# A change to a kernel

A Trainium2 kernel in raw Bass. Each change is traced through the code before it is run; then its result is given, and at the end why.

## The inputs

From the reference program:

~~~python
kernel_name = 'mk_metaformer_d1_conv_nhwc128_321da1'
~~~

The reference program's inputs, by name, type and shape:

~~~text
x: float32 [16, 128, 128, 128]
L0_conv_wq: float32 [128, 128]
L0_conv_bq: float32 [128]
L0_conv_wk: float32 [128, 128]
L0_conv_bk: float32 [128]
L0_conv_wv: float32 [128, 128]
L0_conv_bv: float32 [128]
L0_conv_wo: float32 [128, 128]
L0_conv_bo: float32 [128]
L0_conv_gamma: float32 [128]
L0_conv_beta: float32 [128]
L0_ffn_gate_w: float32 [64, 128]
L0_ffn_gate_b: float32 [64]
L0_ffn_weight1: float32 [64, 129, 512]
L0_ffn_weight2: float32 [64, 513, 128]
~~~

## The kernel

This version passes the check below. Parts that the changes do not touch are left out, as marked.

~~~python
from contextlib import ExitStack
import concourse.bass as bass
from concourse import mybir
F32 = mybir.dt.float32
U32 = mybir.dt.uint32
ALU = mybir.AluOpType
ACT = mybir.ActivationFunctionType
AX = mybir.AxisListType.X
P = 128
W = 128
TI = 4
NI = P // TI
IC = 4
NK = NI // IC
TC = TI * IC
CW = TC * W
IW = TI * W
XR = 4
NO = 3
HEADS = 8
E = 64
K = 8
EPS_C, EPS_O, EPS_T = 1e-6, 1e-5, 1e-5
SI = 8
NS = NI // SI
# ... lines 26 to 38 stand in the diff
    HW = x.shape[2] * x.shape[3]
    SCALE = float(HW) ** -0.5
    LOOP0, LOOPS = 4, (NB - 4) // 2
    LAST = NB + 3
    assert LAST * NI > S_FIN + (NB - 1) * NI and LAST * NI > NB * NI + S_POOL + STEP * (NB - 1)
    x_v = x.rearrange("b c h w -> c b (h w)")
    out_v = out.rearrange("b c h w -> c b (h w)")
    rows_v = out.rearrange("b c h w -> (b c h) w")
    with ExitStack() as ctx:
        def sb(name, shape, dt=F32):
            return ctx.enter_context(nc.sbuf_tensor(name, shape, dt))
        def bank(name):
            return ctx.enter_context(nc.psum_tensor(name, [P, 512], F32))
        def sem(name):
            return ctx.enter_context(nc.semaphore(name))
# ... lines 54 to 91 stand in the diff
        pos = sb("pos", [P, 2 * NS * K])
        hot = sb("hot", [P, K, 2 * NS * K])
        tok8 = sb("tok8", [P, K]); e8 = sb("e8", [P, K]); eL = sb("eL", [P, 2, NS])
        sm = sb("sm", [P, 2 + 2 * NS])
        top8 = sb("top8", [P, K])
        TV = sb("TV", [P, NB * 4])
        TK = sb("TK", [P, NB * 4])
# ... lines 99 to 114 left out
        EQ = place(0, NB, 4, P)
        D = place(0, 2, 4, P)
        first = place(0, 2, 4, P)
        before = place(0, P)
        fold = place(0, E)
        FW = place(0, 2, 4, E)
# ... lines 121 to 131 left out
        V = place(1, 2, 4, W)
        CS = 4
        C = place(1, CS, 4, W)
        WR = 8
        wring = place(1, WR, 2 * HID)
# ... lines 137 to 153 stand in the diff
        s_rows = [sem(f"s_rows{i}") for i in range(4)]; s_sc = [sem(f"s_sc{i}") for i in range(CS)]
        s_w = [sem(f"s_w{i}") for i in range(WR)]
        tnames = ("rowf idx diag row eq fst nf idxs rbn rvar rln rr wv cen fw pmm p_done "
                  "bt btc h hb ht o ot xt v cmm c").split()
        R_ = {n: sem("r_" + n) for n in tnames}
        def val(b):
            c, it = b
            return c if it is None else it * 2 + c
        def cnt(b, per, extra):
            c, it = b
            base = c * per + extra
            return base if it is None else it * (2 * per) + base
        def item(b, t, lag, per=1):
            c, it = b
            off, i = divmod(t - lag, NI)
# ... lines 169 to 174 stand in the diff
            return n if it is None and rest == 0 and 0 <= n < NB else None
        def wait(eng, s, value):
            if not (isinstance(value, int) and value <= 0):
                eng.wait_ge(s, value)
        def dma_uses(b, extra=0):
            c, it = b
            base = 16 * (c // 2 + 1 + extra)
            return base if it is None else it * 16 + base
        def bodies(eng, body):
            for c in range(LOOP0):
                body((c, None))
            with eng.Fori(0, LOOPS) as it:
                body((LOOP0, it))
                body((LOOP0 + 1, it))
            for c in range(NB, LAST):
                body((c, None))
        def chunk(b, k):
            return U[:, b[0] % 2, k, :]
        def utile(b, i, j):
            o = (i % IC) * IW + j * W
            return U[:, b[0] % 2, i // IC, o:o + W]
        def pair(ap, n):
            return ap[:, 2 * n * W:(2 * n + 2) * W].rearrange("p (h w) -> p w h", h=2)
        NCONST = 16 * 11
# ... lines 199 to 206 stand in the diff
            sp.dma_start(bet[:, :], beta.rearrange("(a n) -> a n", a=1).to_broadcast([P, W])).then_inc(s_const, 16)
            sp.dma_start(gwn[:, 0, :], gate_w).then_inc(s_const, 16)
            for g in range(2):
                sp.dma_start(gb2[g * E:(g + 1) * E, :], gate_b.rearrange("(e a) -> e a", a=1)).then_inc(s_const, 16)
            def body(b):
# ... lines 212 to 218 stand in the diff
                    if r := item(b, t, L_STORE, IC):
                        a, k = r
                        n = a[0] % 2 * NK + k
                        wait(sp, s_acc[n], dma_uses(a))
                        bv = val(a)
# ... lines 224 to 230 stand in the diff
            sp.dma_start(b1s, w1[:, W, :]).then_inc(s_bias, 16)
            sp.dma_start(b2s, w2[:, HID, :]).then_inc(s_bias, 16)
            def weights(e, n, s, first):
                if not first:
# ... lines 235 to 243 left out
            for q in range(CS):
                sp.wait_ge(s_sc[q], 64 * (NB // CS))
        @block.gpsimd
        def _(pool):
            gp = nc.gpsimd
# ... lines 249 to 254 stand in the diff
            hd = P // HEADS
            mv = mask[:, :].rearrange("p (h d) -> p h d", d=hd)
            gp.affine_select(out=mv, in_=mv, compare_op=ALU.is_ge, fill=-1e30, base=0,
                             pattern=[[-hd, HEADS], [0, hd]], channel_multiplier=1).then_inc(s_iota, 1)
            for g in range(2):
                pv = pick[:, g, :].rearrange("p (r e) -> p r e", r=2)
                gp.affine_select(out=pv, in_=pv, compare_op=ALU.not_equal, fill=1.0, base=-g * E,
                                 pattern=[[0, 2], [-1, E]], channel_multiplier=1).then_inc(s_iota, 1)
            pool.wait_ge(s_iota, 7)
            gp.affine_select(out=mv, in_=mv, compare_op=ALU.is_ge, fill=-1e30, base=hd - 1,
                             pattern=[[hd, HEADS], [0, hd]], channel_multiplier=-1).then_inc(s_iota, 1)
# ... lines 266 to 279 stand in the diff
                    gp.memset(before, 1.0).then_inc(s_prep, 1)
                    gp.memset(allone, 1.0).then_inc(s_prep, 1)
                    gp.iota(boff, pattern=[[HW, NB]], base=0, channel_multiplier=0,
                            allow_small_or_imprecise_dtypes=True).then_inc(s_prep, 1)
                    pool.wait_ge(s_prep, 3)
                    gp.affine_select(out=before, in_=before, compare_op=ALU.is_gt, fill=0.0,
                                     base=0, pattern=[[-1, P]], channel_multiplier=1).then_inc(s_prep, 1)
                pool.wait_ge(R_["idx"], n + 1)
                wait(pool, R_["rbn"], n - 3)
                for j in range(4):
                    gp.indirect_dma_start(out=R[:, n, j, :], out_offset=None, in_=rows_v,
                                          in_offset=bass.IndirectOffsetOnAxis(ap=idx[:, n, j:j + 1], axis=0),
# ... lines 292 to 323 stand in the diff
            for g in range(0, NB, CS):
                for j in range(4):
                    for n in range(g, g + CS):
                        q = n % CS
# ... lines 328 to 331 left out
                        gp.indirect_dma_start(out=rows_v,
                                              out_offset=bass.IndirectOffsetOnAxis(ap=idxs[:, n, j:j + 1], axis=0),
                                              in_=C[:, q, j, :], in_offset=None,
                                              bounds_check=NB * P * P - 1, oob_is_err=False,
                                              compute_op=ALU.add).then_inc(s_sc[q], 16)
        @block.scalar
# ... lines 338 to 343 stand in the diff
                        a, i = r
                        act.wait_ge(S["tru"], cnt(a, NI, i + 1))
                        wait(act, S["gram"], cnt(a, NI, i - 1))
                        sc.activation(UT[:, i % 2, :], T0[:, :], ACT.Copy).then_inc(S["ut_ready"], 1)
# ... lines 348 to 388 stand in the diff
                        act.wait_ge(S["seg_nm"], cnt(a, NS, s + 1))
                        sc.activation(LTS[:, s % 2, :], LTS[:, s % 2, :], ACT.Exp, bias=NM[:, a[0] % 2, s:s + 1],
                                      accum_out=CD[:, a[0] % 2, 2 * NS * K + s:2 * NS * K + s + 1]).then_inc(S["seg_exp"], 1)
                    if (r := item(b, t, S_ATT, NI)):
                        a, _ = r
# ... lines 394 to 396 left out
                    if (r := item(b, t, S_TEXP, NI)):
                        a, _ = r
# ... lines 399 to 415 left out
            for n in range(NB):
                act.wait_ge(R_["cmm"], n + 1)
                wait(act, s_sc[n % CS], n // CS * 64)
                sc.activation(C[:, n % CS, :, :].rearrange("p j w -> p (j w)"), O[n % 2][:, :], ACT.Copy).then_inc(R_["c"], 1)
        @block.tensor
        def _(pe):
# ... lines 422 to 443 stand in the diff
                        pe.wait_ge(S["ut_ready"], cnt(a, NI, i + 1))
                        if i == 0:
# ... lines 446 to 459 stand in the diff
                        pe.wait_ge(S["seg_exp"], cnt(a, NS, NS))
                        c, it = a
                        pe.wait_ge(S["mt_ready"], cnt(a, 1, 2 if it is not None else min(2, NB - c)))
                        n = 2 * NS * K + NS
# ... lines 464 to 478 stand in the diff
                        pe.wait_ge(S["a1s"], cnt(a, 1, 1))
                        te.matmul(MB[:, 0:P], wT[:, 0, :], A1s[:, :], start=True, stop=False)
                        te.matmul(MB[:, 0:P], bqk[:, 0, :], hbk[:, :], start=False, stop=True).then_inc(S["att"], 1)
                    if (r := item(b, t, S_WP, NI)):
                        a, _ = r
                        pe.wait_ge(S["p_ready"], cnt(a, 1, 1))
                        te.matmul(MB[:, 0:P], At[:, :], wT[:, 2, :], start=True, stop=True).then_inc(S["wp"], 1)
# ... lines 486 to 529 stand in the diff
                        te.matmul((G, O[2])[n % 2][:, :], allone, D[:, n % 2, :, :].rearrange("p j w -> p (j w)"),
                                  start=True, stop=True).then_inc(R_["row"], 1)
                    if (n := late(b, t, S_POOL + 1)) is not None:
                        pe.wait_ge(R_["fw"], n + 1)
                        wait(pe, R_["p_done"], n - 1)
                        for j in range(4):
                            last = te.matmul(O[n % 2][:, 0:E], R[:, n, j, :], FW[:, n % 2, j, :], start=(j == 0), stop=(j == 3))
# ... lines 537 to 545 left out
            def hidden(n, s, uses):
                pe.wait_ge(s_w[s], uses)
                for c in range(HC):
                    last = te.matmul((G, O[2])[s % 2][:, c * NB:(c + 1) * NB], wring[:, s, c * P:(c + 1) * P],
                                     PT[:, bass.ds(n, 1), :], start=True, stop=True)
                last.then_inc(R_["h"], 1)
            def output(n, s):
                pe.wait_ge(R_["ht"], n + 1)
                wait(pe, R_["ot"], n - 1)
                for c in range(HC):
                    last = te.matmul((T0, T1)[s % 2][:, 0:NB], wring[:, s, HID + c * P:HID + (c + 1) * P],
# ... lines 557 to 571 left out
            for n in range(NB):
# ... lines 573 to 577 left out
                for j in range(4):
                    last = te.matmul(O[n % 2][:, j * P:(j + 1) * P], EQ[:, n, j, :], V[:, n % 2, j, :], start=True, stop=True)
                last.then_inc(R_["cmm"], 1)
        @block.vector
        def _(dve):
# ... lines 583 to 590 left out
            link(ve.tensor_reduce(gws[:, 0:1], gwn[:, 0, :], AX, ALU.add))
            link(ve.tensor_scalar(gws[:, 1:2], gws[:, 0:1], 1.0 / W, None, ALU.mult))
            ve.tensor_scalar(gwn[:, 1, :], gwn[:, 0, :], gws[:, 1:2], None, ALU.subtract).then_inc(s_setup, 1)
# ... lines 594 to 623 stand in the diff
                        n = 2 * NS * K + NS
                        mv = MB[:, 0:2 * n].rearrange("p (g n) -> p g n", g=2)
                        ve.tensor_copy(XV[:, :, :], mv[:, :, 0:NS * K])
                        ve.tensor_copy(XT[:, :, :], mv[:, :, NS * K:2 * NS * K])
                        ve.tensor_copy(XS[:, :, :], mv[:, :, 2 * NS * K:n]).then_inc(S["crossed"], 1)
# ... lines 629 to 636 left out
                        dve.wait_ge(S["t1"], cnt(a, 4, 2))
                        ve.tensor_copy(tpf[:, :], tp[:, :]).then_inc(S["t1"], 1)
                        dve.wait_ge(S["t1"], cnt(a, 4, 3))
# ... lines 640 to 650 stand in the diff
                        ve.tensor_copy(A1s[:, :], MB[:, 0:P]).then_inc(S["a1s"], 1)
                    if (r := item(b, t, S_ATT, NI)):
                        a, _ = r
                        dve.wait_ge(S["att"], cnt(a, 1, 1))
                        ve.scalar_tensor_tensor(At[:, :], MB[:, 0:P], SCALE, mask[:, :], ALU.mult, ALU.add).then_inc(S["att_s"], 1)
                        dve.wait_ge(S["att_s"], cnt(a, 1, 1))
                        ve.tensor_reduce(mx[:, 0:1], At[:, :], AX, ALU.max, negate=True).then_inc(S["nmx"], 1)
                    if (r := item(b, t, S_ATT + 1, NI)):
                        a, _ = r
# ... lines 660 to 662 left out
                        ve.tensor_scalar(At[:, :], At[:, :], mx[:, 2:3], None, ALU.mult).then_inc(S["p_ready"], 1)
                    if (r := item(b, t, S_WP, NI)):
                        a, _ = r
                        dve.wait_ge(S["wp"], cnt(a, 1, 1))
                        ve.tensor_copy(WPs[:, :], MB[:, 0:P]).then_inc(S["wps"], 1)
                    if (r := item(b, t, S_MT, NI)):
# ... lines 669 to 681 stand in the diff
                        if i % IC == 0:
# ... lines 683 to 719 stand in the diff
                        ve.max(CD[:, q, s * K:(s + 1) * K], LTS[:, s % 2, :]).then_inc(S["seg_v"], 1)
                    if (r := item(b, t, L_MAXI, SI)):
                        a, s = r
# ... lines 723 to 726 left out
                        ve.tensor_scalar(NM[:, q, s:s + 1], CD[:, q, s * K:s * K + 1], -1.0, None, ALU.mult).then_inc(S["seg_nm"], 1)
                    if (r := item(b, t, S_CAND, NI)):
                        a, _ = r
# ... lines 730 to 740 stand in the diff
                        M = 2 * NS * K
                        dve.wait_ge(S["t1"], cnt(a, 4, 4))
                        xt = XT[:, :, :].rearrange("p g n -> p (g n)").unsqueeze(1).to_broadcast([P, K, M])
# ... lines 744 to 746 left out
                    if (r := item(b, t, S_FIN, NI)):
                        a, _ = r
# ... lines 749 to 756 left out
                        bv = val(a)
                        for g in range(2):
                            h = slice(g * E, (g + 1) * E)
                            ve.tensor_scalar(TV[h, bass.ds(bv * 4, 4)], e8[h, g * 4:g * 4 + 4], sm[h, 1:2], None, ALU.mult)
                            last = ve.tensor_copy(TK[h, bass.ds(bv * 4, 4)], tok8[h, g * 4:g * 4 + 4])
# ... lines 762 to 770 left out
                    if (n := late(b, t, S_POOL)) is not None:
# ... lines 772 to 775 left out
                        for m in range(2):
                            last = ve.bn_stats(stR[:, q, 2 * m:2 * m + 2, :].rearrange("p n s -> p (n s)"),
# ... lines 778 to 784 left out
                        ve.tensor_tensor(wvb[:, q, :], TV[:, n * 4:n * 4 + 4], rR[:, q, :], ALU.mult).then_inc(R_["wv"], 1)
# ... lines 786 to 848 left out
~~~

## The check

Each version is built for the chip and then run in the instruction-level simulator with its race detector on. The run must end, and the outputs must be finite and agree with the reference within bounds. A version can fail by a data race, a semaphore race, a deadlock, NaN or inf, wrong values, a read of memory that it has not written, or a refusal by the build. The simulator fills memory that was never written with NaN and refuses most reads of bytes that still belong to an earlier tile.

## Change 1, to the kernel above

~~~diff
--- before.py
+++ after.py
@@ -26,13 +26,13 @@
 SW = SI * TI // 2 * P
 HID = 512
 HC = HID // P
-L_LOAD, L_BNA, L_STA, L_U, L_TRU, L_UT, L_GRAM = 0, 6, 10, 11, 17, 18, 19
-S_MUT, S_G, S_A1, S_ATT, S_WP, S_MT = 49, 51, 52, 53, 55, 56
-L_MY, L_BNO, L_N, L_GB = 57, 58, 59, 60
-L_BNZ, L_STZ, L_STORE = 67, 71, 66
-L_TRZ, L_ZT, L_LOG, L_SC, L_TR2, L_LTE = 70, 71, 72, 73, 73, 74
-L_MAX, L_MAXI, L_EXP = 82, 86, 87
-S_CAND, S_CROSS, S_TOP, S_TEXP, S_FIN = 111, 112, 112, 114, 115
+L_LOAD, L_BNA, L_RA, L_NMU, L_U, L_TRU, L_UT, L_GRAM = 0, 6, 10, 11, 12, 14, 15, 16
+S_G, S_A1, S_ATT, S_WP, S_MT = 48, 50, 51, 53, 54
+L_MY, L_BNO, L_RO, L_Y, L_BETA, L_ACC = 55, 56, 57, 59, 60, 64
+L_BNZ, L_STORE, L_RZ, L_ZN = 67, 67, 71, 72
+L_TRZ, L_ZT, L_LOG, L_LTE = 73, 74, 75, 76
+L_MAX, L_MAXI, L_EXP = 85, 87, 88
+S_CAND, S_CROSS, S_TOP, S_TEXP, S_FIN = 112, 113, 114, 115, 116
 S_GATH, S_POOL, STEP = 70, 72, 1
 def program(nc, x, wq, bq, wk, bk, wv, wo, gamma, beta, gate_w, gate_b, w1, w2, out):
     NB = x.shape[0]
@@ -54,38 +54,38 @@
         U = sb("U", [P, 2, NK, CW])
         xa = sb("xa", [P, XR, CW])
         UT = sb("UT", [P, 2, IW])
-        zT = sb("zT", [P, 2, IW])
-        Ls = sb("Ls", [P, 2, TI * E])
+        zT = sb("zT", [P, 3, IW])
+        zn = sb("zn", [P, 2, IW])
         LTS = sb("LTS", [P, 2, SW])
         ident = sb("ident", [P, P])
         pick = sb("pick", [P, 2, P])
         gam = sb("gam", [P, W])
         bet = sb("bet", [P, W])
         mask = sb("mask", [P, P])
-        nat = sb("nat", [P, 4, P])
+        wvn = sb("wvn", [P, P])
         wT = sb("wT", [P, 3, P])
         bqk = sb("bqk", [1, 2, P])
         hbk = sb("hbk", [1, P])
         gwn = LTS[0:E, 0, 0:2 * W].rearrange("p (n w) -> p n w", n=2)
+        nat = LTS[:, 1, 0:3 * P].rearrange("p (n f) -> p n f", n=3)
         gws = sb("gws", [E, 2])
         gwT = sb("gwT", [P, E])
         gb2 = sb("gb2", [P, 1])
         stA = sb("stA", [P, 2, TC, 3])
-        vA = sb("vA", [P, TC]); sA = sb("sA", [P, TC]); rA = sb("rA", [P, 2, TC])
-        MU = sb("MU", [P, 2, P])
-        MUT = sb("MUT", [P, 2, P])
-        Gs = sb("Gs", [P, P]); A1s = sb("A1s", [P, P]); At = sb("At", [P, P])
-        WPs = sb("WPs", [P, P])
+        sA = sb("sA", [P, TC]); rA = sb("rA", [P, 2, TC]); nA = sb("nA", [P, 2, TC])
+        eps = sb("eps", [P, 3])
+        Gs = sb("Gs", [P, P]); A1s = sb("A1s", [P, P])
+        At, WPs = Gs, A1s
         mx = sb("mx", [P, 3])
         MT = sb("MT", [P, 2, P])
-        stO = sb("stO", [P, 2, TI, 3])
-        vO = sb("vO", [P, 2, TI]); sO = sb("sO", [P, 2, TI]); rO = sb("rO", [P, 2, TI]); mO = sb("mO", [P, 2, TI])
+        stO = sb("stO", [P, 2, 2 * TI, 3])
+        sO = sb("sO", [P, 2 * TI]); rO = sb("rO", [P, 2, 2 * TI])
         stZ = sb("stZ", [P, 2, TC, 3])
-        vZ = sb("vZ", [P, TC]); sZ = sb("sZ", [P, TC]); rZ = sb("rZ", [P, 2, TC])
+        sZ = sb("sZ", [P, TC]); rZ = sb("rZ", [P, 2, TC])
         CD = sb("CD", [P, 2, 2 * NS * K + NS])
         CI = sb("CI", [P, 2, NS * K], U32)
         NM = sb("NM", [P, 2, NS])
-        ci = sb("ci", [P, 2, NS * K], U32)
+        ci = sb("ci", [P, 3, NS * K], U32)
         soff = sb("soff", [P, NS * K])
         XV = sb("XV", [P, 2, NS * K]); XT = sb("XT", [P, 2, NS * K]); XS = sb("XS", [P, 2, NS])
         tv = sb("tv", [P, K]); tp = sb("tp", [P, K], U32); tpf = sb("tpf", [P, K]); ng = sb("ng", [P, 1])
@@ -137,17 +137,16 @@
         R = xa[:, :, :].rearrange("p a (b j w) -> p (a b) j w", j=4, w=W)
         w1v = w1.rearrange("e d h -> d e h")
         w2v = w2[:, 0:HID, :].rearrange("e (c p) o -> p e c o", p=P)
-        T0, T1, G, LM, LT = (bank(n) for n in ("T0", "T1", "G", "LM", "LT"))
+        T0, T1, G, MB, LT = (bank(n) for n in ("T0", "T1", "G", "MB", "LT"))
         O = [bank(f"O{i}") for i in range(NO)]
-        L, MB = LM[:, 0:TI * E], LM[:, TI * E:512]
-        s_const = sem("s_const"); s_iota = sem("s_iota"); s_setup = sem("s_setup"); s_wtp = sem("s_wtp"); s_wtc = sem("s_wtc")
+        s_const = sem("s_const"); s_iota = sem("s_iota"); s_eps = sem("s_eps"); s_setup = sem("s_setup"); s_wtp = sem("s_wtp"); s_wtc = sem("s_wtc")
         s_x = [sem(f"s_x{i}") for i in range(XR)]
         s_acc = [sem(f"s_acc{i}") for i in range(2 * NK)]
         s_store = [sem(f"s_store{i}") for i in range(2 * NK)]
         s_setup_dve = sem("s_setup_dve")
-        names = ("a_bn a_var a_ln a_rstd a_mu u_ready tru ut_ready gram mut muts g g_copied a1 a1s att att_s "
-                 "nmx pexp prs p_ready wp wps mt mt_ready my o_bn o_var o_ln o_r o_rs n_done pool_g gb "
-                 "z_bn z_var z_ln z_r trz zt_ready lg l_scaled tr2 lt_done seg_v seg_i seg_nm seg_exp "
+        names = ("a_bn a_ln a_rstd a_nmu u_ready tru ut_ready gram g_copied a1 a1s att att_s "
+                 "nmx pexp prs p_ready wp wps mt mt_ready my o_bn o_ln o_r scaled y gb "
+                 "z_bn z_ln z_r zn trz zt_ready lg lt_done seg_v seg_i seg_nm seg_exp "
                  "tick c1 cand cross crossed t1 t2 texp fin").split()
         S = {n: sem("s_" + n) for n in names}
         s_tail = sem("s_tail"); s_prep = sem("s_prep"); s_bias = sem("s_bias")
@@ -169,6 +168,9 @@
             if it is None and not 0 <= c + off < NB:
                 return None
             return ((c + off, it), i // per) if i % per == 0 else None
+        def pair_of(b, t, lag):
+            r = item(b, t, lag)
+            return (r[0], r[1] // 2) if r and r[1] % 2 == 1 else None
         def late(b, t, start):
             c, it = b
             n, rest = divmod((c - NB) * NI + t - start, STEP)
@@ -199,8 +201,9 @@
         block = ctx.enter_context(nc.Block())
         @block.sync
         def _(sp):
-            for i, w in enumerate((wq, wk, wv, wo)):
+            for i, w in enumerate((wq, wk, wo)):
                 sp.dma_start(nat[:, i, :], w).then_inc(s_const, 16)
+            sp.dma_start(wvn[:, :], wv).then_inc(s_const, 16)
             sp.dma_start(bqk[:, 0, :], bq.rearrange("(a n) -> a n", a=1)).then_inc(s_const, 16)
             sp.dma_start(bqk[:, 1, :], bk.rearrange("(a n) -> a n", a=1)).then_inc(s_const, 16)
             sp.dma_start(gam[:, :], gamma.rearrange("(a n) -> a n", a=1).to_broadcast([P, W])).then_inc(s_const, 16)
@@ -212,7 +215,7 @@
                 for t in range(NI):
                     if r := item(b, t, L_LOAD, IC):
                         a, k = r
-                        wait(sp, S["u_ready"], cnt(a, NK, k - XR + 1))
+                        wait(sp, S["u_ready"], cnt(a, NI, IC * (k - XR + 1)))
                         bv = val(a)
                         sp.dma_start(xa[:, k % XR:k % XR + 1, :],
                                      x_v[:, bass.ds(bv, 1), k * CW:(k + 1) * CW]).then_inc(s_x[k % XR], 16)
@@ -224,7 +227,7 @@
                         sp.dma_start(out_v[:, bass.ds(bv, 1), k * CW:(k + 1) * CW],
                                      U[:, a[0] % 2, k:k + 1, :]).then_inc(s_store[n], 16)
             bodies(sp, body)
-            sp.wait_ge(S["trz"], NB * NI)
+            sp.wait_ge(S["zn"], NB * NI)
             for n in range(2 * NK):
                 sp.wait_ge(s_store[n], 16 * (NB // 2))
             sp.sem_inc(s_tail, 1)
@@ -249,6 +252,8 @@
             gp.memset(ident[:, :], 0.0).then_inc(s_iota, 1)
             gp.memset(mask[:, :], 0.0).then_inc(s_iota, 1)
             gp.memset(pick[:, :, :], 0.0).then_inc(s_iota, 1)
+            for n, e in enumerate((EPS_C, EPS_O, EPS_T)):
+                gp.memset(eps[:, n:n + 1], e).then_inc(s_eps, 1)
             pool.wait_ge(s_iota, 3)
             gp.affine_select(out=ident[:, :], in_=ident[:, :], compare_op=ALU.not_equal, fill=1.0, base=0,
                              pattern=[[-1, P]], channel_multiplier=1).then_inc(s_iota, 1)
@@ -266,14 +271,16 @@
             for g in range(2):
                 pool.wait_ge(s_iota, 8 + g)
                 gp.iota(soff[g * E:(g + 1) * E, :].rearrange("p (s k) -> p s k", k=K),
-                        pattern=[[2 * SI * TI // 2, NS], [0, K]], base=g, channel_multiplier=0,
+                        pattern=[[SI * TI, NS], [0, K]], base=g * TI, channel_multiplier=0,
                         allow_small_or_imprecise_dtypes=True).then_inc(s_iota, 1)
             pool.wait_ge(s_iota, 10)
             gp.iota(pos[:, :], pattern=[[1, 2 * NS * K]], base=0, channel_multiplier=0,
                     allow_small_or_imprecise_dtypes=True).then_inc(s_iota, 1)
             pool.wait_ge(s_const, NCONST)
-            gam_b = gam[:, :].unsqueeze(1).to_broadcast([P, 2 * TI, W])
-            bet_b = bet[:, :].unsqueeze(1).to_broadcast([P, 2 * TI, W])
+            bet_b = bet[:, :].unsqueeze(1).to_broadcast([P, TI, W])
+            def rows(a, i):
+                o = i % IC * IW
+                return chunk(a, i // IC)[:, o:o + IW].rearrange("p (h w) -> p h w", w=W)
             def gather(n):
                 if n == 0:
                     pool.wait_ge(s_tail, 1)
@@ -292,32 +299,39 @@
                                           ).then_inc(s_rows[n % 4], 16)
             def body(b):
                 for t in range(NI):
-                    if r := item(b, t, L_U, IC):
+                    if r := item(b, t, L_NMU, IC):
                         a, k = r
                         pool.wait_ge(S["a_rstd"], cnt(a, NK, k + 1))
-                        wait(pool, S["trz"], cnt(a, NI, IC * k + IC - 2 * NI))
-                        wait(pool, s_store[a[0] % 2 * NK + k], dma_uses(a, -1))
-                        gp.tensor_tensor(chunk(a, k).rearrange("p (h w) -> p h w", w=W),
-                                         xa[:, k % XR, :].rearrange("p (h w) -> p h w", w=W),
-                                         rA[:, k % 2, :].unsqueeze(2).to_broadcast([P, TC, W]),
-                                         ALU.mult).then_inc(S["u_ready"], 1)
-                    if r := item(b, t, L_GB):
-                        a, i = r
-                        if i % 2 == 1:
-                            p = i // 2
-                            pool.wait_ge(S["n_done"], cnt(a, NI, i + 1))
-                            o = p % 2 * 2 * IW
-                            v = chunk(a, i // IC)[:, o:o + 2 * IW].rearrange("p (h w) -> p h w", w=W)
-                            gp.tensor_tensor(v, v, gam_b, ALU.mult).then_inc(S["pool_g"], 1)
-                            pool.wait_ge(S["pool_g"], cnt(a, NI // 2, p + 1))
-                            gp.tensor_tensor(v, v, bet_b, ALU.add).then_inc(S["gb"], 1)
-                            if p % 2 == 1:
-                                k = i // IC
-                                pool.wait_ge(S["gb"], cnt(a, NI // 2, p + 1))
-                                bv = val(a)
-                                gp.dma_start(U[:, a[0] % 2, k:k + 1, :],
-                                             x_v[:, bass.ds(bv, 1), k * CW:(k + 1) * CW],
-                                             accum_op=ALU.add).then_inc(s_acc[a[0] % 2 * NK + k], 16)
+                        wait(pool, S["u_ready"], cnt(a, NI, IC * (k - 1)))
+                        gp.tensor_tensor(nA[:, k % 2, :], stA[:, k % 2, :, 1], rA[:, k % 2, :], ALU.mult).then_inc(S["a_nmu"], 1)
+                        pool.wait_ge(S["a_nmu"], cnt(a, 2 * NK, 2 * k + 1))
+                        gp.tensor_scalar(nA[:, k % 2, :], nA[:, k % 2, :], -1.0, None, ALU.mult).then_inc(S["a_nmu"], 1)
+                    if r := item(b, t, L_BETA):
+                        a, i = r
+                        pool.wait_ge(S["y"], cnt(a, NI, i + 1))
+                        gp.tensor_tensor(rows(a, i), rows(a, i), bet_b, ALU.add).then_inc(S["gb"], 1)
+                    if r := item(b, t, L_Y):
+                        a, i = r
+                        pool.wait_ge(S["scaled"], cnt(a, NI, i + 1))
+                        pool.wait_ge(S["o_r"], cnt(a, NI // 2, i // 2 + 1))
+                        gp.tensor_tensor(rows(a, i), rows(a, i),
+                                         rO[:, i // 2 % 2, i % 2 * TI:(i % 2 + 1) * TI].unsqueeze(2).to_broadcast([P, TI, W]),
+                                         ALU.mult).then_inc(S["y"], 1)
+                    if r := item(b, t, L_ACC, IC):
+                        a, k = r
+                        pool.wait_ge(S["gb"], cnt(a, NI, IC * k + IC))
+                        bv = val(a)
+                        gp.dma_start(U[:, a[0] % 2, k:k + 1, :],
+                                     x_v[:, bass.ds(bv, 1), k * CW:(k + 1) * CW],
+                                     accum_op=ALU.add).then_inc(s_acc[a[0] % 2 * NK + k], 16)
+                    if r := item(b, t, L_ZN):
+                        a, i = r
+                        k = i // IC
+                        pool.wait_ge(S["z_r"], cnt(a, NK, k + 1))
+                        wait(pool, S["trz"], cnt(a, NI, i - 1))
+                        gp.tensor_tensor(zn[:, i % 2, :].rearrange("p (h w) -> p h w", w=W), rows(a, i),
+                                         rZ[:, k % 2, i % IC * TI:(i % IC + 1) * TI].unsqueeze(2).to_broadcast([P, TI, W]),
+                                         ALU.mult).then_inc(S["zn"], 1)
                     if (n := late(b, t, S_GATH)) is not None:
                         gather(n)
             bodies(pool, body)
@@ -338,6 +352,7 @@
         def _(act):
             sc = nc.scalar
             sc.preload_act_table_set("natural_log_exp_and_others")
+            act.wait_ge(s_eps, 3)
             def body(b):
                 for t in range(NI):
                     if r := item(b, t, L_UT):
@@ -348,41 +363,48 @@
                     if r := item(b, t, L_ZT):
                         a, i = r
                         act.wait_ge(S["trz"], cnt(a, NI, i + 1))
-                        wait(act, S["lg"], cnt(a, NI, i - 1))
-                        sc.activation(zT[:, i % 2, :], T1[:, :], ACT.Copy).then_inc(S["zt_ready"], 1)
-                    if r := item(b, t, L_BNO):
-                        a, i = r
-                        act.wait_ge(S["o_var"], cnt(a, NI, i + 1))
-                        sc.activation(sO[:, i % 2, :], vO[:, i % 2, :], ACT.Ln).then_inc(S["o_ln"], 1)
-                        act.wait_ge(S["o_ln"], cnt(a, NI, i + 1))
-                        sc.activation(rO[:, i % 2, :], sO[:, i % 2, :], ACT.Exp, scale=-0.5).then_inc(S["o_r"], 1)
-                    if r := item(b, t, L_LTE):
-                        a, i = r
-                        act.wait_ge(S["tr2"], cnt(a, NI, i + 1))
-                        s = i // SI
-                        if i % SI == 0:
+                        wait(act, S["lg"], cnt(a, NI // 2, (i - 3) // 2 + 1 if i >= 3 else (0, 0, -1)[i]))
+                        sc.activation(zT[:, i % 3, :], T1[:, :], ACT.Copy).then_inc(S["zt_ready"], 1)
+                    if r := pair_of(b, t, L_LTE):
+                        a, p = r
+                        act.wait_ge(S["lg"], cnt(a, NI // 2, p + 1))
+                        s = p // (SI // 2)
+                        if p % (SI // 2) == 0:
                             wait(act, S["seg_exp"], cnt(a, NS, s - 1))
-                        o = i % SI * TI * E
-                        sc.activation(LTS[:, s % 2, o:o + TI * E], LT[:, 0:TI * E], ACT.Identity,
+                        o = p % (SI // 2) * IW
+                        sc.activation(LTS[:, s % 2, o:o + IW], LT[:, :], ACT.Identity,
                                       bias=gb2[:, 0:1]).then_inc(S["lt_done"], 1)
-                    if r := item(b, t, L_N):
-                        a, i = r
-                        act.wait_ge(S["o_rs"], cnt(a, NI, i + 1))
+                    if r := pair_of(b, t, L_RO):
+                        a, p = r
+                        act.wait_ge(S["o_bn"], cnt(a, NI, 2 * p + 2))
+                        sc.activation(sO[:, :], stO[:, p % 2, :, 2], ACT.Ln, scale=1.0 / W, bias=eps[:, 1:2]).then_inc(S["o_ln"], 1)
+                        act.wait_ge(S["o_ln"], cnt(a, NI // 2, p + 1))
+                        wait(act, S["y"], cnt(a, NI, 2 * p - 2))
+                        sc.activation(rO[:, p % 2, :], sO[:, :], ACT.Exp, scale=-0.5).then_inc(S["o_r"], 1)
+                    if r := item(b, t, L_RA, IC):
+                        a, k = r
+                        act.wait_ge(S["a_bn"], cnt(a, NI, IC * k + IC))
+                        sc.activation(sA[:, :], stA[:, k % 2, :, 2], ACT.Ln, scale=1.0 / W, bias=eps[:, 0:1]).then_inc(S["a_ln"], 1)
+                        act.wait_ge(S["a_ln"], cnt(a, NK, k + 1))
+                        wait(act, S["a_nmu"], cnt(a, 2 * NK, 2 * (k - 1)))
+                        sc.activation(rA[:, k % 2, :], sA[:, :], ACT.Exp, scale=-0.5).then_inc(S["a_rstd"], 1)
+                    if r := item(b, t, L_U):
+                        a, i = r
+                        k = i // IC
+                        act.wait_ge(S["a_nmu"], cnt(a, 2 * NK, 2 * k + 2))
+                        wait(act, S["zn"], cnt(a, NI, i + 1 - 2 * NI))
+                        wait(act, s_store[a[0] % 2 * NK + k], dma_uses(a, -1))
                         for j in range(TI):
-                            last = sc.activation(utile(a, i, j), O[i % NO][:, j * W:(j + 1) * W], ACT.Identity,
-                                                 scale=rO[:, i % 2, j:j + 1], bias=mO[:, i % 2, j:j + 1])
-                        last.then_inc(S["n_done"], 1)
-                    if r := item(b, t, L_STA, IC):
+                            h = i % IC * TI + j
+                            last = sc.activation(utile(a, i, j), xa[:, k % XR, h * W:(h + 1) * W], ACT.Identity,
+                                                 scale=rA[:, k % 2, h:h + 1], bias=nA[:, k % 2, h:h + 1])
+                        last.then_inc(S["u_ready"], 1)
+                    if r := item(b, t, L_RZ, IC):
                         a, k = r
-                        act.wait_ge(S["a_var"], cnt(a, NK, k + 1))
-                        sc.activation(sA[:, :], vA[:, :], ACT.Ln).then_inc(S["a_ln"], 1)
-                        act.wait_ge(S["a_ln"], cnt(a, NK, k + 1))
-                        sc.activation(rA[:, k % 2, :], sA[:, :], ACT.Exp, scale=-0.5).then_inc(S["a_rstd"], 1)
-                    if r := item(b, t, L_STZ, IC):
-                        a, k = r
-                        act.wait_ge(S["z_var"], cnt(a, NK, k + 1))
-                        sc.activation(sZ[:, :], vZ[:, :], ACT.Ln).then_inc(S["z_ln"], 1)
+                        act.wait_ge(S["z_bn"], cnt(a, NI, IC * k + IC))
+                        sc.activation(sZ[:, :], stZ[:, k % 2, :, 2], ACT.Ln, scale=1.0 / W, bias=eps[:, 2:3]).then_inc(S["z_ln"], 1)
                         act.wait_ge(S["z_ln"], cnt(a, NK, k + 1))
+                        wait(act, S["zn"], cnt(a, NI, IC * (k - 1)))
                         sc.activation(rZ[:, k % 2, :], sZ[:, :], ACT.Exp, scale=-0.5).then_inc(S["z_r"], 1)
                     if r := item(b, t, L_EXP, SI):
                         a, s = r
@@ -422,22 +444,36 @@
             te = nc.tensor
             pe.wait_ge(s_iota, 7)
             pe.wait_ge(s_const, NCONST)
-            for n, i in enumerate((0, 1, 3)):
-                last = te.transpose(T0[:, n * P:(n + 1) * P], nat[:, i, :], ident[:, :])
+            for n in range(3):
+                last = te.transpose(T0[:, n * P:(n + 1) * P], nat[:, n, :], ident[:, :])
             last.then_inc(s_wtp, 1)
             pe.wait_ge(s_setup, 1)
-            te.transpose(L[:, 0:E], gwn[:, 1, :], ident[0:E, 0:E]).then_inc(s_wtp, 1)
+            te.transpose(MB[:, 0:E], gwn[:, 1, :], ident[0:E, 0:E]).then_inc(s_wtp, 1)
             pe.wait_ge(s_wtc, 2)
             def product(a, i):
                 if i == 0:
                     pe.wait_ge(S["mt_ready"], cnt(a, 1, 1))
-                wait(pe, S["n_done"], cnt(a, NI, i - NO + 1 if i >= NO else i - 1))
+                wait(pe, S["scaled"], cnt(a, NI, i - NO + 1 if i >= NO else (-1, 0, -2)[i]))
                 o = i % IC * IW
                 te.matmul(O[i % NO][:, :], MT[:, a[0] % 2, :], chunk(a, i // IC)[:, o:o + IW],
                           start=True, stop=True).then_inc(S["my"], 1)
             def body(b):
                 for t in range(NI):
-                    if (r := item(b, t, L_MY)) and r[1] >= 2:
+                    if r := item(b, t, L_TRU):
+                        a, i = r
+                        pe.wait_ge(S["u_ready"], cnt(a, NI, i + 1))
+                        wait(pe, S["ut_ready"], cnt(a, NI, i))
+                        for j in range(TI):
+                            last = te.transpose(T0[:, j * W:(j + 1) * W], utile(a, i, j), ident[:, :])
+                        last.then_inc(S["tru"], 1)
+                    if r := item(b, t, L_TRZ):
+                        a, i = r
+                        pe.wait_ge(S["zn"], cnt(a, NI, i + 1))
+                        wait(pe, S["zt_ready"], cnt(a, NI, i))
+                        for j in range(TI):
+                            last = te.transpose(T1[:, j * W:(j + 1) * W], zn[:, i % 2, j * W:(j + 1) * W], ident[:, :])
+                        last.then_inc(S["trz"], 1)
+                    if r := item(b, t, L_MY):
                         product(*r)
                     if r := item(b, t, L_GRAM):
                         a, i = r
@@ -446,14 +482,8 @@
                             wait(pe, S["g_copied"], cnt(a, 1, 0))
                         for j in range(TI):
                             v = UT[:, i % 2, j * W:(j + 1) * W]
-                            last = te.matmul(G[:, 0:P], v, v, start=(i == 0 and j == 0), stop=False)
+                            last = te.matmul(G[:, 0:P], v, v, start=(i == 0 and j == 0), stop=(i == NI - 1 and j == TI - 1))
                         last.then_inc(S["gram"], 1)
-                        if i == NI - 1:
-                            pe.wait_ge(S["muts"], cnt(a, 1, 1))
-                            te.matmul(G[:, 0:P], MUT[:, 1, :], MUT[:, 0, :], start=False, stop=True).then_inc(S["g"], 1)
-                    if any(item(b, t, stage, NI) for stage in (S_CROSS, S_MUT, S_A1, S_ATT, S_WP, S_MT)):
-                        if r := item(b, t - 1, L_LOG):
-                            pe.wait_ge(S["l_scaled"], cnt(r[0], NI, r[1] + 1))
                     if (r := item(b, t, S_CROSS, NI)):
                         a, _ = r
                         pe.wait_ge(S["cand"], cnt(a, 1, 1))
@@ -464,15 +494,11 @@
                         for g in range(2):
                             last = te.matmul(MB[:, g * n:(g + 1) * n], pick[:, g, :], CD[:, a[0] % 2, :], start=True, stop=True)
                         last.then_inc(S["cross"], 1)
-                    if (r := item(b, t, S_MUT, NI)):
-                        a, _ = r
-                        pe.wait_ge(S["a_mu"], cnt(a, NK, NK))
+                    if (r := item(b, t, S_A1, NI)):
+                        a, _ = r
+                        pe.wait_ge(S["g_copied"], cnt(a, 1, 1))
                         wait(pe, S["crossed"], cnt(a, 1, -1))
                         wait(pe, S["mt_ready"], cnt(a, 1, 0))
-                        te.transpose(MB[:, 0:P], MU[:, a[0] % 2, :], ident[:, :]).then_inc(S["mut"], 1)
-                    if (r := item(b, t, S_A1, NI)):
-                        a, _ = r
-                        pe.wait_ge(S["g_copied"], cnt(a, 1, 1))
                         te.matmul(MB[:, 0:P], Gs[:, :], wT[:, 1, :], start=True, stop=True).then_inc(S["a1"], 1)
                     if (r := item(b, t, S_ATT, NI)):
                         a, _ = r
@@ -486,44 +512,14 @@
                     if (r := item(b, t, S_MT, NI)):
                         a, _ = r
                         pe.wait_ge(S["wps"], cnt(a, 1, 1))
-                        te.matmul(MB[:, 0:P], nat[:, 2, :], WPs[:, :], start=True, stop=True).then_inc(S["mt"], 1)
-                    if r := item(b, t, L_TRU):
-                        a, i = r
-                        if i % IC == 0:
-                            pe.wait_ge(S["u_ready"], cnt(a, NK, i // IC + 1))
-                        wait(pe, S["ut_ready"], cnt(a, NI, i))
-                        for j in range(TI):
-                            last = te.transpose(T0[:, j * W:(j + 1) * W], utile(a, i, j), ident[:, :])
-                        last.then_inc(S["tru"], 1)
-                    if r := item(b, t, L_TR2):
-                        a, i = r
-                        pe.wait_ge(S["l_scaled"], cnt(a, NI, i + 1))
-                        wait(pe, S["lt_done"], cnt(a, NI, i))
-                        for j in range(TI // 2):
-                            last = te.transpose(LT[:, j * P:(j + 1) * P], Ls[:, i % 2, j * P:(j + 1) * P], ident[:, :])
-                        last.then_inc(S["tr2"], 1)
-                    if r := item(b, t, L_LOG):
-                        a, i = r
-                        pe.wait_ge(S["zt_ready"], cnt(a, NI, i + 1))
-                        wait(pe, S["l_scaled"], cnt(a, NI, i))
-                        for stage, read in ((S_CROSS, "crossed"), (S_MUT, "muts"), (S_A1, "a1s"), (S_ATT, "att_s"),
-                                            (S_WP, "wps"), (S_MT, "mt_ready")):
-                            if m := item(b, t, stage, NI):
-                                pe.wait_ge(S[read], cnt(m[0], 1, 1))
-                        for j in range(TI):
-                            last = te.matmul(L[:, j * E:(j + 1) * E], zT[:, i % 2, j * W:(j + 1) * W], gwT[:, :],
-                                             start=True, stop=True)
+                        te.matmul(MB[:, 0:P], wvn[:, :], WPs[:, :], start=True, stop=True).then_inc(S["mt"], 1)
+                    if r := pair_of(b, t, L_LOG):
+                        a, p = r
+                        pe.wait_ge(S["zt_ready"], cnt(a, NI, 2 * p + 2))
+                        wait(pe, S["lt_done"], cnt(a, NI // 2, p))
+                        for g in range(2):
+                            last = te.matmul(LT[g * E:(g + 1) * E, :], gwT[:, :], zT[:, (2 * p + g) % 3, :], start=True, stop=True)
                         last.then_inc(S["lg"], 1)
-                    if r := item(b, t, L_TRZ):
-                        a, i = r
-                        if i % IC == 0:
-                            pe.wait_ge(s_acc[a[0] % 2 * NK + i // IC], dma_uses(a))
-                        wait(pe, S["zt_ready"], cnt(a, NI, i))
-                        for j in range(TI):
-                            last = te.transpose(T1[:, j * W:(j + 1) * W], utile(a, i, j), ident[:, :])
-                        last.then_inc(S["trz"], 1)
-                    if (r := item(b, t, L_MY)) and r[1] < 2:
-                        product(*r)
                     if (n := late(b, t, S_POOL)) is not None:
                         pe.wait_ge(R_["diag"], n + 1)
                         wait(pe, R_["eq"], n - 1)
@@ -594,30 +590,26 @@
             dve.wait_ge(s_wtp, 1)
             ve.tensor_copy(wT[:, :, :], T0[:, 0:3 * P].rearrange("p (n f) -> p n f", n=3)).then_inc(s_wtc, 1)
             dve.wait_ge(s_wtp, 2)
-            ve.tensor_copy(gwT[:, :], L[:, 0:E]).then_inc(s_wtc, 1)
+            ve.tensor_copy(gwT[:, :], MB[:, 0:E]).then_inc(s_wtc, 1)
             dve.wait_ge(s_iota, 11)
             def body(b):
                 for t in range(NI):
                     if (r := item(b, t, S_G, NI)):
                         a, _ = r
-                        dve.wait_ge(S["g"], cnt(a, 1, 1))
+                        dve.wait_ge(S["gram"], cnt(a, NI, NI))
                         ve.tensor_copy(Gs[:, :], G[:, 0:P]).then_inc(S["g_copied"], 1)
                     if r := item(b, t, L_BNO):
                         a, i = r
                         dve.wait_ge(S["my"], cnt(a, NI, i + 1))
+                        wait(dve, S["o_ln"], cnt(a, NI // 2, i // 2 - 1))
+                        o = i % IC * IW
                         for n in range(TI // 2):
-                            last = ve.bn_stats(stO[:, i % 2, 2 * n:2 * n + 2, :].rearrange("p n s -> p (n s)"), pair(O[i % NO], n))
+                            h = i % 2 * TI + 2 * n
+                            last = ve.bn_stats(stO[:, i // 2 % 2, h:h + 2, :].rearrange("p n s -> p (n s)"), pair(O[i % NO], n))
                         last.then_inc(S["o_bn"], 1)
-                        dve.wait_ge(S["o_bn"], cnt(a, NI, i + 1))
-                        ve.tensor_scalar(vO[:, i % 2, :], stO[:, i % 2, :, 2], 1.0 / W, EPS_O, ALU.mult, ALU.add).then_inc(S["o_var"], 1)
-                    if r := item(b, t, L_SC):
-                        a, i = r
-                        dve.wait_ge(S["lg"], cnt(a, NI, i + 1))
-                        wait(dve, S["tr2"], cnt(a, NI, i - 1))
-                        ve.tensor_tensor(Ls[:, i % 2, :].rearrange("p (h e) -> p h e", e=E),
-                                         L[:, 0:TI * E].rearrange("p (h e) -> p h e", e=E),
-                                         rZ[:, i // IC % 2, i % IC * TI:(i % IC + 1) * TI].unsqueeze(2).to_broadcast([P, TI, E]),
-                                         ALU.mult).then_inc(S["l_scaled"], 1)
+                        ve.tensor_tensor(chunk(a, i // IC)[:, o:o + IW].rearrange("p (h w) -> p h w", w=W),
+                                         O[i % NO][:, :].rearrange("p (h w) -> p h w", w=W),
+                                         gam[:, :].unsqueeze(1).to_broadcast([P, TI, W]), ALU.mult).then_inc(S["scaled"], 1)
                     if (r := item(b, t, S_TOP, NI)):
                         a, _ = r
                         dve.wait_ge(S["cross"], cnt(a, 1, 1))
@@ -640,11 +632,6 @@
                         M = 2 * NS * K
                         ve.tensor_tensor(hot[:, :, :], pos[:, :].unsqueeze(1).to_broadcast([P, K, M]),
                                          tpf[:, :].unsqueeze(2).to_broadcast([P, K, M]), ALU.is_equal).then_inc(S["t1"], 1)
-                    if (r := item(b, t, S_MUT, NI)):
-                        a, _ = r
-                        dve.wait_ge(S["mut"], cnt(a, 1, 1))
-                        ve.tensor_copy(MUT[:, 0, :], MB[:, 0:P])
-                        ve.tensor_scalar(MUT[:, 1, :], MB[:, 0:P], -float(W), None, ALU.mult).then_inc(S["muts"], 1)
                     if (r := item(b, t, S_A1, NI)):
                         a, _ = r
                         dve.wait_ge(S["a1"], cnt(a, 1, 1))
@@ -669,13 +656,6 @@
                         a, _ = r
                         dve.wait_ge(S["mt"], cnt(a, 1, 1))
                         ve.tensor_copy(MT[:, a[0] % 2, :], MB[:, 0:P]).then_inc(S["mt_ready"], 1)
-                    if r := item(b, t, L_STA + 1, IC):
-                        a, k = r
-                        dve.wait_ge(S["a_rstd"], cnt(a, NK, k + 1))
-                        ve.tensor_tensor(MU[:, a[0] % 2, k * TC:(k + 1) * TC], stA[:, k % 2, :, 1], rA[:, k % 2, :], ALU.mult).then_inc(S["a_mu"], 1)
-                    if r := item(b, t, L_STZ + 1, IC):
-                        a, k = r
-                        dve.wait_ge(S["z_r"], cnt(a, NK, k + 1))
                     if r := item(b, t, L_BNA):
                         a, i = r
                         k = i // IC
@@ -683,37 +663,25 @@
                             c, it = a
                             base = 16 * (2 * c + k // XR + 1)
                             dve.wait_ge(s_x[k % XR], base if it is None else it * 64 + base)
-                            wait(dve, S["a_mu"], cnt(a, NK, k - 1))
+                            wait(dve, S["a_nmu"], cnt(a, 2 * NK, 2 * (k - 1)))
                         for n in range(TI // 2):
                             j = i % IC * TI + 2 * n
                             last = ve.bn_stats(stA[:, k % 2, j:j + 2, :].rearrange("p n s -> p (n s)"), pair(xa[:, k % XR, :], j // 2))
                         last.then_inc(S["a_bn"], 1)
-                    if r := item(b, t, L_STA, IC):
-                        a, k = r
-                        dve.wait_ge(S["a_bn"], cnt(a, NI, IC * k + IC))
-                        wait(dve, S["u_ready"], cnt(a, NK, k - 1))
-                        ve.tensor_scalar(vA[:, :], stA[:, k % 2, :, 2], 1.0 / W, EPS_C, ALU.mult, ALU.add).then_inc(S["a_var"], 1)
-                    if r := item(b, t, L_BNO):
-                        a, i = r
-                        dve.wait_ge(S["o_r"], cnt(a, NI, i + 1))
-                        ve.scalar_tensor_tensor(mO[:, i % 2, :], stO[:, i % 2, :, 1], -1.0, rO[:, i % 2, :], ALU.mult, ALU.mult).then_inc(S["o_rs"], 1)
                     if r := item(b, t, L_BNZ):
                         a, i = r
                         k = i // IC
                         if i % IC == 0:
                             dve.wait_ge(s_acc[a[0] % 2 * NK + k], dma_uses(a))
+                            wait(dve, S["z_ln"], cnt(a, NK, k - 1))
                         for n in range(TI // 2):
                             j = i % IC * TI + 2 * n
                             last = ve.bn_stats(stZ[:, k % 2, j:j + 2, :].rearrange("p n s -> p (n s)"), pair(chunk(a, k), j // 2))
                         last.then_inc(S["z_bn"], 1)
-                    if r := item(b, t, L_STZ, IC):
-                        a, k = r
-                        dve.wait_ge(S["z_bn"], cnt(a, NI, IC * k + IC))
-                        ve.tensor_scalar(vZ[:, :], stZ[:, k % 2, :, 2], 1.0 / W, EPS_T, ALU.mult, ALU.add).then_inc(S["z_var"], 1)
                     if r := item(b, t, L_MAX, SI):
                         a, s = r
                         q = a[0] % 2
-                        dve.wait_ge(S["lt_done"], cnt(a, NI, SI * s + SI))
+                        dve.wait_ge(S["lt_done"], cnt(a, NI // 2, (SI * s + SI) // 2))
                         if s == 0:
                             wait(dve, S["cross"], cnt(a, 1, -1))
                         dve.sem_inc(S["tick"], 1)
@@ -730,11 +698,14 @@
                         q = a[0] % 2
                         dve.wait_ge(S["seg_i"], cnt(a, NS, NS))
                         ve.tensor_scalar(ci[:, 0, :], CI[:, q, :], P - 1, 7, ALU.bitwise_and, ALU.logical_shift_left)
-                        ve.tensor_scalar(ci[:, 1, :], CI[:, q, :], 7, 1, ALU.logical_shift_right, ALU.logical_shift_left).then_inc(S["c1"], 1)
-                        dve.wait_ge(S["c1"], cnt(a, 2, 1))
+                        ve.tensor_scalar(ci[:, 1, :], CI[:, q, :], 7, None, ALU.logical_shift_right)
+                        ve.tensor_scalar(ci[:, 2, :], CI[:, q, :], 9, 2, ALU.logical_shift_right, ALU.logical_shift_left).then_inc(S["c1"], 1)
+                        dve.wait_ge(S["c1"], cnt(a, 3, 1))
                         tk = CD[:, q, NS * K:2 * NS * K]
                         ve.tensor_tensor(tk, ci[:, 0, :], ci[:, 1, :], ALU.add).then_inc(S["c1"], 1)
-                        dve.wait_ge(S["c1"], cnt(a, 2, 2))
+                        dve.wait_ge(S["c1"], cnt(a, 3, 2))
+                        ve.tensor_tensor(tk, tk, ci[:, 2, :], ALU.add).then_inc(S["c1"], 1)
+                        dve.wait_ge(S["c1"], cnt(a, 3, 3))
                         ve.tensor_tensor(tk, tk, soff[:, :], ALU.add).then_inc(S["cand"], 1)
                     if (r := item(b, t, S_TOP + 1, NI)):
                         a, _ = r
~~~

### Trace

1. Hunks in order.
   - Lags: new `L_RA, L_NMU, L_U, ... L_ZN`; `S_GATH, S_POOL, STEP = 70, 72, 1` is unchanged.
   - Buffers: zT gets 3 slots, `zn` is new, Ls, MU and MUT go. `nat` becomes a view of LTS slot 1, `wvn` is new, `At, WPs = Gs, A1s`. stO and rO become pair-wide, `eps` is new, ci gets 3 rows.
   - PSUM and semaphores: `MB` is now a whole bank. Names are revised, with `zn`, `y`, `scaled`, `a_nmu` and `s_eps` added.
   - Helper `pair_of`.
   - SP: weight loads, xa reuse wait, and the tail wait now on `S["zn"]`.
   - Pool: eps memsets, soff pattern, nA, beta, y, accumulate DMA, zn.
   - ACT: zT slots, LT copy by pair, Ln with eps bias, U written here.
   - PE: wo/wv sources, product waits, transposes of zn, logits straight into LT, MU correction removed.
   - DVE: gamma multiply out of PSUM, removed variance ops, three-part index.

2. Constants: NI = 128/4 = 32, NK = 8, NS = 4, IW = 512, SW = 2048. Space: zT +2048, zn +4096, wvn +512, Ls -2048, nat -2048, MU and MUT -2048, At and WPs -1024 bytes per partition. The sum is -512, with only small tiles besides. Banks are T0, T1, G, MB, LT and O0..O2, which is 8. No growth matters.

3. Is `nat` overwritten before PE has read it? The PE transposes raise `s_wtp`, DVE copies and raises `s_wtc`, and PE waits for 2 before any body. ACT writes LTS only after `lg`, raised later on PE. wq, wk and wo fill nat 0, 1 and 2, so wT keeps its order, and the mt matmul reads `wvn`. Closed by `pe.wait_ge(s_wtc, 2)`.

4. U path. Load chunk k waits for `u_ready` of 4(k-3), which covers all four tiles of chunk k-4, the previous owner of the xa slot. nA for chunk k waits for u_ready 4(k-1), covering the readers of chunk k-2. rA waits for `a_nmu` 2(k-1), which covers both reads of chunk k-2. `stA` has the same wait on DVE. ACT overwrites U after `S["zn"]` reaches i+1-64, two batches back, and after the store. All close.

5. zT with three slots over 32 tiles: the previous batch leaves tile 30 in slot 0, tile 31 in slot 1 and tile 29 in slot 2. The readers are pairs 15, 15 and 14, so the relative lg counts are 0, 0 and -1, exactly `(0, 0, -1)[i]`. For i = 3 the count is 1, pair 0, the reader of tile 0. For i = 31 it is 15, pair 14, the reader of tile 28. The O banks behave alike: i = 0, 1, 2 need scaled -1, 0, -2, and the tuple says so.

6. Do two start=True matmuls in bank LT disturb each other? Outputs go to partitions 0..63 and 64..127. The Trainium skill's page on PSUM says the clear covers only the written 32-partition quadrants, so the halves are independent. `lt_done` p and `lg` p+1 keep ACT and PE apart.

7. Indices: an LTS column holds c = pp·512 + j·128 + channel, with tile 2pp+g. The row is 32s + 8pp + 4g + j. The code gives (c>>7) = 4pp+j, plus ((c>>9)<<2) = 4pp, plus soff = 32s + 4g. These agree. c1 is raised three times per batch and the waits use per = 3.

8. At aliased to Gs: At is written after `att`, which follows the a1 matmul that read Gs. WPs is written after `wp`, which follows the att matmul that read A1s. The next batch's Gs copy waits for `gram`, raised later on PE. This closes.

9. Output norm: DVE multiplies O into U after `my`; `scaled` comes after bn_stats on the same engine. Pool y waits for `scaled` and `o_r`, beta waits for `y`, and the accumulate for chunk k at 64+4k follows beta 4k+3 at 63+4k. BNZ waits for s_acc. z_r for chunk k comes at 71+4k after BNZ 4k+3 at 70+4k, and zn at 72+4k follows.

10. The tail. SP now runs `sp.wait_ge(S["zn"], NB * NI)` before `sp.sem_inc(s_tail, 1)`. Before the change that wait was on trz, raised by PE. Now zn is raised by Pool. Pool's `gather(0)` begins with `pool.wait_ge(s_tail, 1)`. Is the last zn issued on Pool before gather(0)?
   - `late(b, t, S_GATH)` gives n = 0 when (c-NB)·32 + t - 70 = 0, so c = NB+2, t = 6.
   - At that body, L_ZN: t - 72 = -66, and divmod by 32 gives (-3, 30). That is batch NB-1, tile 30, issued just before gather(0).
   - At t = 7: -65 gives (-3, 31). Tile 31, the last, lies one step after gather(0).

11. So at gather(0) Pool has issued NB·32 - 1 zn multiplies, and `S["zn"]` can reach at most that. SP needs NB·32 and does not raise `s_tail`. Pool waits on `s_tail` and cannot reach t = 7. `s_tail` has no other printed increment. The Trainium skill's overview gives each engine its own instruction stream, and this wait sits in Pool's stream ahead of the missing multiply, so a cycle exists.

12. Does the old arrangement explain the constant? The old trz lag was 70, so its last item came at 70+31-32 = 69 on PE, a different engine, before step 70. The new last zn is at 72+31-32 = 71, on the waiting engine itself. The assertions on LAST give 128 > 116 and 96 > 72+NB-1; neither compares L_ZN with S_GATH.

13. Other engines cannot free it: PE TRZ for tile 31 waits for zn NB·32, and ZT, LOG and the last segment follow it. Everything after that starves. No earlier race or refusal emerged in steps 2 to 9.

14. Forecast: the steady state is consistent, and the handover to the tail is not. Pool waits for `s_tail` while the last zn it owes stands behind that wait, on every schedule. A deadlock is expected.

Verdict before the run: it deadlocks (chance of passing: 3 in 100).

### Result

The version deadlocked.

~~~text
DeadlockException: Deadlock detected!
simulate(): machine quiescent with 35 timeline(s) still parked — deadlock:
  core 0 I-1113: parked on SemWait { wait: SyncWait { sync_type: semaphore, id: 145, ant_name: Some("s_a_rstd"), wait_mode: sem_ge_imm, wait_value: Some(25), wait_reg: None }, receive_overhead_ns: 8 }
  core 0 I-13323: parked on SemWait { wait: SyncWait { sync_type: semaphore, id: 164, ant_name: Some("s_my"), wait_mode: sem_ge_imm, wait_value: Some(52), wait_reg: None }, receive_overhead_ns: 11 }
  core 0 I-136: parked on SemWait { wait: SyncWait { sync_type: semaphore, id: 147, ant_name: Some("s_u_ready"), wait_mode: sem_ge_imm, wait_value: Some(96), wait_reg: None }, receive_overhead_ns: 0 }
  core 0 I-4622: parked on SemWait { wait: SyncWait { sync_type: semaphore, id: 177, ant_name: Some("s_lg"), wait_mode: sem_ge_imm, wait_value: Some(16), wait_reg: None }, receive_overhead_ns: 8 }
  core 0 I-9026: parked on SemWait { wait: SyncWait { sync_type: semaphore, id: 176, ant_name: Some("s_zt_ready"), wait_mode: sem_ge_imm, wait_value: Some(33), wait_reg: None }, receive_overhead_ns: 29 }
[cut]
~~~

## Trying a fix

The visible waits include `s_zt_ready` at 33 and `s_lg` at 16; the rest is cut. By the code, the first is PE's transpose of batch 1, tile 1. With `L_TRZ` 73 it stands at step 32+73+1 = 106, ahead of the logits for batch 0, pair 15, at 75+31 = 106. ACT's copy of batch 1, tile 0, also step 106, must raise `zt_ready` to 33, but slot 0 held tile 30, so it first waits for `lg` 16, from that pair. That is a ring. Pair 15 must precede the transpose; `L_LOG` 74 puts it at 105 with counts unchanged. The same slip stands in steps 10 and 11: the last `zn` is at 71, `gather(0)` at 70. `S_GATH` 71 puts it behind.

~~~diff
--- before.py
+++ after.py
@@ -31,8 +31,8 @@
 L_MY, L_BNO, L_RO, L_Y, L_BETA, L_ACC = 55, 56, 57, 59, 60, 64
 L_BNZ, L_STORE, L_RZ, L_ZN = 67, 67, 71, 72
-L_TRZ, L_ZT, L_LOG, L_LTE = 73, 74, 75, 76
+L_TRZ, L_ZT, L_LOG, L_LTE = 73, 74, 74, 76
 L_MAX, L_MAXI, L_EXP = 85, 87, 88
 S_CAND, S_CROSS, S_TOP, S_TEXP, S_FIN = 112, 113, 114, 115, 116
-S_GATH, S_POOL, STEP = 70, 72, 1
+S_GATH, S_POOL, STEP = 71, 72, 1
 def program(nc, x, wq, bq, wk, bk, wv, wo, gamma, beta, gate_w, gate_b, w1, w2, out):
     NB = x.shape[0]
~~~

Logits for pair p now stand at step 75+2p. Their `zt_ready` and `lt_done` come from ACT's same step, and those ACT items need of PE only earlier steps, besides `seg_exp` at a segment's first pair, which an earlier ACT step raises, so no new ring appears. `gather(0)` shares step 71 with the last `zn`, which Pool issues first, and still precedes `S_POOL` 72. No buffer or count changes. The main risk is a left-out tail line that depends on the old `S_GATH`, or a race or value fault which the deadlocks hid. Chance of passing: 82 in 100.

The patched version passed the check.

The run confirms the two lag edits together; neither was run alone, so the `S_GATH` edit rests on the printed code, and the patched version was not run on a chip. The patch cures both cycles. It gives up a step between ACT's copy and the logits, and starts the gathers a step later. For the first cycle a fourth `zT` slot with its `lg` counts to match, or the logits placed before `L_TRZ` in PE's body, would also do by the printed code.

## Why change 1 failed

The work that releases a wait must not itself stand behind a wait that needs the first one passed, directly or through other engines. The rule comes from the code, with the Trainium skill's overview page: each engine has its own instruction stream and synchronizes only by semaphores. A chip would hang too.

Before the change `zT` had two slots, which divide the 32 tiles, so the reuse distance was the same at the boundary. Each tile had its own logits, and PE's body placed them ahead of `L_TRZ`.

The tail follows the same rule: a wait must not stand in an engine's stream ahead of work that its release needs. The old wait there was on `trz`, raised by PE, not by the engine that waits for `s_tail`.

The trace in hindsight. The outcome was right by a wrong cause: steps 10 to 12 decided it on the `s_tail` cycle, which the run never reached. By the printed code that cycle is a real second fault (not run alone), and the patched version lacks it.

Step 5 has correct slots and counts but never places the `lg` 16 wait against PE's order. In step 4 "both reads" is inexact: the `a_nmu` count covers Pool's one read of `rA`, while ACT's own reads of it as `scale` for chunk k-2 are covered by ACT's wait on `tru` for that chunk's last tile, earlier in the same step.

Step 14 is false where it says "the steady state is consistent": the stall comes at step 106, long before the tail. The result settles that the boundary cycle is met first. It does not test the tail.

To carry over. When the slot index of a ring restarts each batch and its depth does not divide the number of tiles in a batch, take the shorter reuse distance at the boundary and place its wait against the body order of the engine that must satisfy it, as well as checking the count.
